# A change to a kernel

A Trainium2 kernel in raw Bass. Each change is traced through the code before it is run; then its result is given, and at the end why.

## The inputs

From the reference program:

~~~python
kernel_name = 'mk_decoder_postln_d1_seqx_r8_7bde76'
~~~

The reference program's inputs, by name, type and shape:

~~~text
x: float32 [8, 128, 512]
ctx_1024: float32 [8, 128, 128]
mask_SxS2_ff0: float32 [128, 128]
L0_attn_in_proj_w: float32 [18560, 512]
L0_attn_conv_w: float32 [10240, 1, 4]
L0_attn_conv_b: float32 [10240]
L0_attn_dt_bias: float32 [128]
L0_attn_A_log: float32 [128]
L0_attn_D: float32 [128]
L0_attn_norm_w: float32 [8192]
L0_attn_out_proj_w: float32 [512, 8192]
L0_ffn_W_gate: float16 [1792, 512]
L0_ffn_W_up: float16 [1792, 512]
L0_ffn_W_down: float16 [512, 1792]
~~~

## The kernel

This version passes the check below. Parts that the changes do not touch are left out, as marked.

~~~python
from contextlib import ExitStack
import numpy as np
import concourse.bass as bass
from concourse import mybir
F32 = mybir.dt.float32
F32R = mybir.dt.float32r
F16 = mybir.dt.float16
BF16 = mybir.dt.bfloat16
ALU = mybir.AluOpType
ACT = mybir.ActivationFunctionType
AX = mybir.AxisListType
P = 128
BATCH = 8
SEQ = 128
HID = 512
TOK = BATCH * SEQ
KD = HID // P
HALF = 512
HB = HALF // SEQ
HEADS = 128
HD = 64
GROUPS = 8
TILES = HEADS * HD // P
TPG = TILES // GROUPS
TPH = 4
TAPS = 4
EPS = 1e-5
NEVER = -3.0e38
WARM = 14
GATE0, HS0, B0, C0, DT0 = 0, TILES, 2 * TILES, 2 * TILES + GROUPS, 2 * TILES + 2 * GROUPS
PER = TPG + 1
STEPS = GROUPS * PER
def holds_bc(s):
    return s % PER == 0
def tile_at(s):
    return s - s // PER - 1
def conv_at(s):
    return 2 * s + 2 * ((s + PER - 1) // PER)
KV = 8
REP = 4
AD = 16
FF = 1792
MT = FF // P
CHUNKS = BATCH * KD
VW = 32
X2_STEPS = (25, 27, 29, 31)
FAR = 3.0e38
def build(nc, x_nat, x_t, w_in, conv_w, conv_b, dt_bias, a_log, d_skip, norm_w, w_out, ctx_nat, ctx_t, attn_mask,
          w_gate, w_up, w_down, out):
    cum_dram = nc.dram_tensor("cum_scratch", [HEADS + 2, 2, HALF], F32).ap()
    ctx = ExitStack()
    with ctx:
        def sem(name):
            return ctx.enter_context(nc.semaphore(name))
        def sb(name, shape, dt, stack=ctx):
            return stack.enter_context(nc.sbuf_tensor(name, shape, dt))
        def bank(name):
            return ctx.enter_context(nc.psum_tensor(name, [P, HALF], F32))
        ps_hs = [bank("ps_hs0"), bank("ps_hs1")]
        ps_gate = [bank("ps_gate0"), bank("ps_gate1")]
# ... lines 61 to 63 left out
        acc = sb("acc", [P, BATCH, HID], F32)
# ... lines 65 to 67 left out
        def sb2(name, shape, dt):
            return sb(name, shape, dt, s2)
# ... lines 70 to 103 left out
        def sb3(name, shape, dt):
            return sb(name, shape, dt, s3)
# ... lines 106 to 122 left out
        att = sb3("att", [P, 2, 256], F32)
        rec = sb3("rec", [P, 2, REP, REP, 1], F32)
        neg_max = sb3("neg_max", [P, 3, 2 * REP], F32)
# ... lines 126 to 132 left out
        pr = [sb3(f"pr{i}", [P, 2 * REP, SEQ], F32) for i in range(2)] + [pr2]
        pr_t = [sb3(f"pr_t{i}", [P, 2, HALF], F32) for i in range(2)] + [pr_t2]
# ... lines 135 to 142 left out
        S = {n: sem(n) for n in (
            "passed", "id_zero", "ident_ok", "ones_ok", "ones_r_ok", "par_in", "x_in", "xt_in0", "xt_in1",
            "xt_in2", "xt_in3", "x_hi_ok", "x_lo_ok",
            "wdt_in", "wdt_hi", "wdt_lo", "ps_dt", "dt_act", "dt_dve", "dt_pool", "a_exp", "dt_tr", "dt_tok_ok", "cum_out",
            "cum_tr", "neg_cum_ok",
            "cb_ps", "cb_sb",
            "w_in0", "w_in1", "w_hi_ok", "w_lo_ok", "hs_ps", "gate_ps", "c_ok", "tap",
            "silu_ok", "sg_ok", "tr_ok", "xdt_ok", "bc_in0", "bc_in1", "bc_ok", "causal", "exp_ok", "m_ok",
            "y_ps", "t_ok", "g_ok", "g_hi_ok", "g_lo_ok", "sq_ok", "sq_add", "wo_in0", "wo_in1", "wo_sc_ok", "wo_hi_ok", "wo_lo_ok",
            "o_ps", "gacc_ok", "ss_ps", "sqs_hi", "sqs_lo", "ss_diag", "half_ok", "ss_half", "rstd_v", "rstd_root", "rstd_inv", "acc_ok",
            "k_in", "v_in", "m3_in", "m3_neg", "v_zero", "v_ones", "v_ok", "kbd_m", "kbd_ok",
            "st1", "mv1", "var1", "root1", "exp_table", "inv1", "eps1", "pow1", "x1_ok", "q_ps", "q_sb",
            "s_ps", "s_max", "p_exp", "pt_ps", "pt_a", "pt_v", "pv_ps", "pvs_ok", "back_ps", "rec_ok", "att_ok",
            "xa_ok", "st2", "mv2", "eps2", "pow2", "x2_ok", "x2_tr", "x2_hi_ok", "x2_lo_ok",
            "wg_in", "wu_in", "wd_in0", "wd_in1", "wd_ok", "gate4_ps", "up4_ps", "sil_ok", "h_ok", "h_hi_ok", "h_lo_ok",
            "dn_ps", "r_ok", "st3", "mv3", "var3", "root3", "inv3", "y_ok", "y_st0", "y_st1",
        )}
        W_IN = [S["w_in0"], S["w_in1"]]
        BC_IN = [S["bc_in0"], S["bc_in1"]]
        WO_IN = [S["wo_in0"], S["wo_in1"]]
        WD_IN = [S["wd_in0"], S["wd_in1"]]
        Y_ST = [S["y_st0"], S["y_st1"]]
        XT_IN = [S[f"xt_in{k}"] for k in range(KD)]
        def need(eng, semaphore, value):
            if value > 0:
                eng.wait_ge(semaphore, value)
        def wait_alone(eng, semaphore, value):
            eng.wait_ge(semaphore, value)
            eng.sem_inc(S["passed"], 1)
        def half(ap, h):
            return ap[:, h * HB:(h + 1) * HB, :]
        def flat(ap):
            return ap.rearrange("p b s -> p (b s)")
        x_raw = g_acc[:, :, :].rearrange("p (k h) s -> p k (h s)", k=KD)
        dt_v, dt_u, dt_w, dt_l = (x_raw[:, k, :] for k in range(KD))
        def mm3(eng, ps, whi, wlo, xhi, xlo, k, n):
            eng.matmul(ps, whi, xhi, start=(k == 0), stop=False)
            eng.matmul(ps, whi, xlo, start=False, stop=False)
            return eng.matmul(ps, wlo, xhi, start=False, stop=(k == n - 1))
        def project(eng, ps, slot, sub, h, ks=range(KD)):
            t0, t1 = h * HALF, (h + 1) * HALF
            for k in ks:
                ins = mm3(eng, ps[:, :], w_hi[slot][:, sub, k, :], w_lo[slot][:, sub, k, :],
                          x_hi[:, k, t0:t1], x_lo[:, k, t0:t1], k, KD)
            return ins
        def tap_ap(ps, h, j):
            src = ps[:, :].rearrange("p (b s) -> p b s", s=SEQ)[:, :, 0:SEQ - j]
            return src, conv[h][:, :, j:SEQ]
        S_PS = (ps_hs, ps_dec)
        LAST_PS = ps_hs + ps_gate + ps_dec + ps_gate
        PV_PS = ps_y[0]
        BACK_PS = ps_y[1]
        block = ctx.enter_context(nc.Block())
        @block.sync
        def _(sp):
            def w_tile(dst, e):
                return sp.dma_start(dst, w_in[e])
            def w_load(s):
                if holds_bc(s):
                    tiles = (B0 + s // PER, C0 + s // PER)
                else:
                    tiles = (HS0 + tile_at(s), GATE0 + tile_at(s))
                for sub in range(2):
                    w_tile(w_raw[s % 2][:, sub], tiles[sub]).then_inc(W_IN[s % 2], 16)
            def cum_load(t, bh):
                src = cum_dram[2 * t:2 * t + 2, bh, :].unsqueeze(0).broadcast_to([P, 2, HALF])
                sp.dma_start(cum_bc[bh][:, :, :], src).then_inc(BC_IN[bh], 16)
# ... lines 210 to 222 left out
            w_load(1)
            sp.dma_start(acc[:, :, :], x_nat.rearrange("(b p) d -> p b d", p=P)).then_inc(S["x_in"], 16)
            for s in range(2):
                sp.wait_ge(S["w_lo_ok"], s + 1)
# ... lines 227 to 261 left out
            sp.wait_ge(S["exp_ok"], 4 * TILES)
            sp.wait_ge(S["k_in"], 16 * 2 * REP)
            sp.dma_start(wg_sb[:, :, :], w_gate).then_inc(S["wg_in"], 16)
            sp.dma_start(wu_sb[:, :, :], w_up).then_inc(S["wu_in"], 16)
# ... lines 266 to 275 left out
        def _(pool):
# ... lines 277 to 282 left out
            def w_lo_part(slot, subs):
                return gp.tensor_tensor(w_lo[slot][:, subs], w_raw[slot][:, subs],
                                        w_hi[slot][:, subs].bitcast(F32), ALU.subtract)
            def split(s):
                slot = s % 2
                wait_alone(pool, W_IN[slot], 32 * (s // 2) + 32)
                if s >= 2:
                    pool.wait_ge(S["gate_ps"], 2 * s - 2)
                gp.tensor_copy(w_hi[slot][:, :], w_raw[slot][:, :]).then_inc(S["w_hi_ok"], 1)
                pool.wait_ge(S["w_hi_ok"], s + 1)
                w_lo_part(slot, slice(0, 2)).then_inc(S["w_lo_ok"], 1)
            def keep_causal(t, bh):
                wait_alone(pool, BC_IN[bh], 16 * t + 16)
                part = cum_bc[bh][:, :, :].rearrange("p e (b s) -> p (e b) s", s=SEQ)
                gp.affine_select(out=part, in_=part, compare_op=ALU.is_ge, fill=NEVER, base=0,
                                 pattern=[[0, 2 * HB], [1, SEQ]], channel_multiplier=-1).then_inc(S["causal"], 1)
            def differences(t, bh):
                if t == 0:
                    pool.wait_ge(S["neg_cum_ok"], bh + 1)
                pool.wait_ge(S["causal"], 2 * t + bh + 1)
                part = cum_bc[bh][:, :, :].rearrange("p e (b s) -> p e b s", s=SEQ)
                start = half(neg_cum, bh)[:, :, 2 * t:2 * t + 2].rearrange("p b e -> p e b").unsqueeze(3)
                gp.tensor_tensor(part, part, start.broadcast_to([P, 2, HB, SEQ]), ALU.add).then_inc(S["bc_ok"], 1)
            def add_square(t, bh):
                wait_alone(pool, S["sq_ok"], 2 * t + bh + 1)
                part = sq_acc[:, bh * HALF:(bh + 1) * HALF]
                if t % TPG == 0:
                    if t:
                        wait_alone(pool, S["ss_ps"], t // TPG)
                    gp.tensor_copy(part, sq_tmp[:, bh, :]).then_inc(S["sq_add"], 1)
                else:
                    pool.wait_ge(S["sq_add"], 2 * t + bh - 1)
                    gp.tensor_tensor(part, part, sq_tmp[:, bh, :], ALU.add).then_inc(S["sq_add"], 1)
            pool.wait_ge(S["ones_ok"], 1)
            gp.tensor_copy(ones_r[:, :], ones[:, :]).then_inc(S["ones_r_ok"], 1)
            gp.memset(minus_half[:, :], -0.5).then_inc(S["half_ok"], 1)
            pool.wait_ge(S["half_ok"], 1)
            def split_squares(g):
                pool.wait_ge(S["sq_add"], 2 * TPG * (g + 1))
                wait_alone(pool, S["o_ps"], 2 * BATCH * (g + 1))
                gp.tensor_copy(g_hi[:, 0, :], sq_acc[:, :]).then_inc(S["sqs_hi"], 1)
                pool.wait_ge(S["sqs_hi"], g + 1)
                gp.tensor_tensor(g_lo[:, 0, :], sq_acc[:, :], g_hi[:, 0, :].bitcast(F32), ALU.subtract)\
                    .then_inc(S["sqs_lo"], 1)
            pool.wait_ge(S["wdt_hi"], 1)
            w_lo_part(1, slice(0, 1)).then_inc(S["wdt_lo"], 1)
            pool.wait_ge(S["w_lo_ok"], 1)
            pool.wait_ge(S["ps_dt"], 2)
# ... lines 331 to 334 left out
            pool.wait_ge(S["dt_act"], 6)
            gp.tensor_tensor(dt_l, dt_l, dt_u, ALU.subtract).then_inc(S["dt_pool"], 1)
            pool.wait_ge(S["dt_pool"], 2)
            gp.tensor_tensor(dt_v, dt_v, dt_l, ALU.add).then_inc(S["dt_pool"], 1)
            pool.wait_ge(S["dt_pool"], 3)
            gp.tensor_scalar(dt_v, dt_v, 100.0, 0.0, ALU.min, ALU.max).then_inc(S["dt_pool"], 1)
            pool.wait_ge(S["dt_pool"], 4)
            gp.tensor_tensor(dt_u, dt_v, a_col[:, 0:1].broadcast_to([P, TOK]), ALU.mult).then_inc(S["dt_pool"], 1)
            pool.wait_ge(S["dt_dve"], 2 + BATCH)
            split(2)
# ... lines 345 to 348 left out
            for s in range(STEPS):
# ... lines 350 to 371 left out
                gp.tensor_tensor(wo_lo[:, j, :], wo_sc[:, t % 2, :], wo_hi[:, j, :].bitcast(F32),
                                 ALU.subtract).then_inc(S["wo_lo_ok"], 1)
            pool.wait_ge(S["gate_ps"], 2 * STEPS)
            gp.memset(v_ext[:, :, :, :], 0.0).then_inc(S["v_zero"], 1)
# ... lines 376 to 380 left out
                             compare_op=ALU.is_ge, fill=0.0, base=AD - 1, pattern=[[64, 2], [AD, REP]],
                             channel_multiplier=-1).then_inc(S["kbd_m"], 1)
            pool.wait_ge(S["kbd_m"], 2)
            gp.tensor_tensor(kbd_mask[:, 0, :], kbd_mask[:, 0, :], kbd_mask[:, 1, :], ALU.add).then_inc(S["kbd_m"], 1)
            pool.wait_ge(S["v_zero"], 1)
            gp.memset(v_ext[:, :, :, AD:AD + 1], 1.0).then_inc(S["v_ones"], 1)
            pool.wait_ge(S["v_ones"], 1)
            wait_alone(pool, S["v_in"], 16)
            gp.tensor_copy(v_ext[:, :, :, 0:AD], v_raw[:, :, :].rearrange("p b (g d) -> p b g d", d=AD))\
                .then_inc(S["v_ok"], 1)
            pool.wait_ge(S["kbd_m"], 3)
            pool.wait_ge(S["k_in"], 16 * 2 * REP)
            def powers(stage, cols):
                pool.wait_ge(S[f"mv{stage}"], cols.stop)
                gp.tensor_scalar(rstd[stage - 1][:, cols], mv[stage - 1][:, cols, 1], EPS, None, ALU.add)\
                    .then_inc(S[f"eps{stage}"], 1)
                pool.wait_ge(S[f"eps{stage}"], 1 + (cols.stop == BATCH))
                gp.tensor_tensor(rstd[stage - 1][:, cols], rstd[stage - 1][:, cols], minus_half[:, cols], ALU.pow)\
                    .then_inc(S[f"pow{stage}"], 1)
            for i in range(CHUNKS):
                need(pool, S["s_ps"], 2 * i - 2)
                gp.tensor_tensor(k_bd[i % 2][:, :, :],
                                 k_rep[:, i // KD, i % KD, :].unsqueeze(1).broadcast_to([P, REP, SEQ]),
                                 kbd_mask[:, 0, :].unsqueeze(2).broadcast_to([P, REP, SEQ]),
                                 ALU.mult).then_inc(S["kbd_ok"], 1)
                if i == 4:
                    powers(1, slice(2, HB))
                if i == 9:
                    powers(1, slice(HB, BATCH))
                if i == 25:
                    powers(2, slice(0, HB))
            pool.wait_ge(S["acc_ok"], BATCH * GROUPS)
            pool.wait_ge(S["o_ps"], 2 * BATCH * GROUPS)
            for m in range(MT):
                wait_alone(pool, WD_IN[m % 2], 16 * (m // 2) + 16)
                gp.tensor_copy(wd_sb[:, m, :], wd_raw[:, m % 2, :]).then_inc(S["wd_ok"], 1)
            powers(2, slice(HB, BATCH))
        @block.scalar
        def _(act):
            sc = nc.scalar
            act.wait_ge(S["wdt_in"], 16)
            sc.activation(w_hi[1][:, 0], w_raw[1][:, 0], ACT.Copy).then_inc(S["wdt_hi"], 1)
            for k in range(KD):
                act.wait_ge(XT_IN[k], 16)
                sc.activation(x_hi[:, k, :], x_raw[:, k, :], ACT.Copy).then_inc(S["x_hi_ok"], 1)
            act.wait_ge(W_IN[0], 32)
            sc.activation(w_hi[0][:, :], w_raw[0][:, :], ACT.Copy).then_inc(S["w_hi_ok"], 1)
            act.wait_ge(S["par_in"], 16 * 7)
            sc.activation(a_col[:, :], a_col[:, :], ACT.Exp).then_inc(S["a_exp"], 1)
            act.wait_ge(S["x_lo_ok"], KD)
            for h in range(2):
# ... lines 432 to 434 left out
            act.wait_ge(S["dt_act"], 2)
            sc.activation(dt_u, dt_u, ACT.Exp, scale=-1.0).then_inc(S["dt_act"], 1)
            for h in range(2):
                sc.activation(dt_v[:, h * HALF:(h + 1) * HALF], ps_y[h][:, :], ACT.Relu, bias=dtb_col[:, :])\
                    .then_inc(S["dt_act"], 1)
            def conv_channels(s, sub):
                if holds_bc(s):
                    return TILES + (0, GROUPS)[sub] + s // PER
                return tile_at(s)
            def first_tap(s, sub, h):
                c = conv_at(s) + 2 * sub + h
                need(act, S["silu_ok"], c - 1)
                if sub:
                    act.wait_ge(S["gate_ps"], 2 * s + h + 1)
                else:
                    act.wait_ge(S["hs_ps"], 2 * s + h + 1)
                at = conv_channels(s, sub)
                sc.activation(flat(conv[h][:, :, :]), (ps_hs, ps_gate)[sub][h][:, :], ACT.Identity,
                              bias=cbias[:, at:at + 1], scale=cw[:, at, TAPS - 1:TAPS]).then_inc(S["c_ok"], 1)
            def slot_free(s, h):
                if s < 2:
                    return
                if holds_bc(s - 2):
                    act.wait_ge(S["cb_ps"], 2 * ((s - 2) // PER) + 2)
                else:
                    act.wait_ge(S["g_ok"], 2 * tile_at(s - 2) + h + 1)
            def silu(s, sub, h):
                c = conv_at(s) + 2 * sub + h
                slot_free(s, h)
                act.wait_ge(S["tap"], 3 * c + 3)
                sc.activation(half((hs, sg)[sub][s % 2], h), conv[h][:, :, :], ACT.Silu).then_inc(S["silu_ok"], 1)
            def gate(s, h):
                slot_free(s, h)
                act.wait_ge(S["gate_ps"], 2 * s + h + 1)
                sc.activation(flat(half(sg[s % 2], h)), ps_gate[h][:, :], ACT.Silu).then_inc(S["sg_ok"], 1)
            def decay(t, q):
                bh, e = q // 2, q % 2
                if e == 0:
                    act.wait_ge(S["bc_ok"], 2 * t + bh + 1)
                if t % TPG == 0 and bh == 0:
                    act.wait_ge(S["cb_sb"], 2 * (t // TPG) + e + 1)
                need(act, S["m_ok"], 4 * t + q - 1)
                sc.activation(ps_dec[e][:, :], cum_bc[bh][:, e, :], ACT.Exp).then_inc(S["exp_ok"], 1)
            def squares(t, bh):
                act.wait_ge(S["g_ok"], 2 * t + bh + 1)
                sc.activation(g_hi[:, t % TPH, bh * HALF:(bh + 1) * HALF], ps_y[bh][:, :], ACT.Copy)\
                    .then_inc(S["g_hi_ok"], 1)
                need(act, S["sq_add"], 2 * t + bh - 1)
                sc.activation(sq_tmp[:, bh, :], ps_y[bh][:, :], ACT.Square).then_inc(S["sq_ok"], 1)
            def root_group(g):
                act.wait_ge(S["rstd_v"], g + 1)
                sc.activation(rstd_g[:, :], rstd_g[:, :], ACT.Sqrt).then_inc(S["rstd_root"], 1)
            first_tap(0, 0, 0)
            act.wait_ge(S["dt_dve"], 1)
            sc.activation(dt_l, dt_w, ACT.Ln).then_inc(S["dt_act"], 1)
            first_tap(0, 0, 1)
            silu(0, 0, 0)
# ... lines 492 to 495 left out
            def scale_out(t):
                act.wait_ge(WO_IN[t % 2], 16 * (t // 2) + 16)
                need(act, S["wo_lo_ok"], t - 1)
                sc.activation(wo_sc[:, t % 2, :], wo_raw[:, t % 2, :], ACT.Copy, scale=nw[:, t:t + 1])\
                    .then_inc(S["wo_sc_ok"], 1)
            for s in range(STEPS):
                more = s + 1 < STEPS
                if s == 0:
# ... lines 504 to 512 left out
                    for h in range(2):
                        act.wait_ge(S["cum_tr"], h + 1)
                        sc.activation(half(neg_cum, h), ps_y[h][:, :].rearrange("p (b h) -> p b h", b=HB), ACT.Copy,
                                      scale=-1.0).then_inc(S["neg_cum_ok"], 1)
                    silu(1, 0, 1)
                    gate(1, 1)
# ... lines 519 to 562 left out
            root_group(GROUPS - 1)
            act.wait_ge(S["gate_ps"], 2 * STEPS)
            def root(stage, n, cols):
                act.wait_ge(S[f"var{stage}"], n + 1)
                part = rstd[stage - 1][:, cols]
                sc.activation(part, part, ACT.Sqrt).then_inc(S[f"root{stage}"], 1)
            def keep_queries(b):
                act.wait_ge(S["q_ps"], b + 1)
                need(act, S["s_ps"], 2 * KD * (b - 1))
                sc.activation(q_t[b % 2][:, :, :].rearrange("p k s -> p (k s)"), PV_PS[:, :], ACT.Copy,
                              scale=-AD ** -0.5).then_inc(S["q_sb"], 1)
            def exponentials(i, par):
                act.wait_ge(S["s_max"], 2 * i + par + 1)
                for r in range(REP):
                    n = par * REP + r
                    e = sc.activation(pr[i % 3][:, n, :], pr[i % 3][:, n, :], ACT.Exp, scale=-1.0,
                                      bias=neg_max[:, i % 3, n:n + 1])
                e.then_inc(S["p_exp"], 1)
            def keep_turned(i):
                act.wait_ge(S["pt_ps"], 2 * i + 1)
                need(act, S["pv_ps"], 2 * (i - 3) + 2)
                sc.activation(pr_t[i % 3][:, 0, :], ps_gate[0][:, :], ACT.Copy).then_inc(S["pt_a"], 1)
            def keep_values(n):
                act.wait_ge(S["pv_ps"], 4 * n + 4)
                need(act, S["back_ps"], n - 1)
                sc.activation(pvs[n % 2][:, :], PV_PS[:, :], ACT.Copy).then_inc(S["pvs_ok"], 1)
            def x2_high(b, ps):
                act.wait_ge(S["x2_tr"], b + 1)
                sc.activation(x2_hi[:, :, b * SEQ:(b + 1) * SEQ], ps[:, :].rearrange("p (k s) -> p k s", k=KD),
                              ACT.Copy).then_inc(S["x2_hi_ok"], 1)
            root(1, 0, slice(0, 2))
            keep_queries(0)
            sc.activation(rstd[2][:, 0:1], ones[:, 0:1], ACT.Exp).then_inc(S["exp_table"], 1)
            act.wait_ge(S["g_ok"], 2 * TILES)
            for i in range(1, CHUNKS + 3):
                if 0 <= i - 3 < CHUNKS:
                    keep_turned(i - 3)
                if i % KD == 1 and 1 < i // KD + 1 < BATCH:
                    keep_queries(i // KD + 1)
                if i - 1 < CHUNKS:
                    exponentials(i - 1, 0)
                if i in X2_STEPS:
                    x2_high(X2_STEPS.index(i), BACK_PS)
                if i % 2 == 0 and i >= 6:
                    keep_values((i - 6) // 2)
                if i - 1 < CHUNKS:
                    exponentials(i - 1, 1)
                if i == 1:
                    keep_queries(1)
            def hidden(hf, m):
                i = hf * MT + m
                act.wait_ge(S["gate4_ps"], i + 1)
                need(act, S["h_ok"], i - 1)
                sc.activation(sil[:, i % 2, :], ps_hs[i % 2][:, :], ACT.Silu).then_inc(S["sil_ok"], 1)
                act.wait_ge(S["h_ok"], i + 1)
                sc.activation(h_hi[:, m, :], h_f[:, i % 2, :], ACT.Copy).then_inc(S["h_hi_ok"], 1)
            for hf in range(2):
                for m in range(MT):
# ... lines 621 to 628 left out
        def _(dve):
# ... lines 630 to 637 left out
            def taps(s, sub, h):
                c = conv_at(s) + 2 * sub + h
                at = TILES + (0, GROUPS)[sub] + s // PER if holds_bc(s) else tile_at(s)
                dve.wait_ge(S["c_ok"], c + 1)
                for n in range(1, TAPS):
                    src, dst = tap_ap((ps_hs, ps_gate)[sub][h], h, n)
                    if n > 1:
                        dve.wait_ge(S["tap"], 3 * c + n - 1)
                    v.scalar_tensor_tensor(out=dst, in0=src, scalar=cw[:, at, TAPS - 1 - n:TAPS - n], in1=dst,
                                           op0=ALU.mult, op1=ALU.add).then_inc(S["tap"], 1)
            def keep_cb(g, bh):
                dve.wait_ge(S["cb_ps"], 2 * g + bh + 1)
                need(dve, S["m_ok"], 4 * TPG * g)
                v.tensor_copy(flat(half(cb, bh)), ps_dec[bh][:, :]).then_inc(S["cb_sb"], 1)
            def add_group(g, b):
                need(dve, S["acc_ok"], BATCH * (g - 1) + b + 1)
                v.scalar_tensor_tensor(out=acc[:, b, :], in0=g_acc[:, b, :], scalar=rstd_g[:, b:b + 1],
                                       in1=acc[:, b, :], op0=ALU.mult, op1=ALU.add).then_inc(S["acc_ok"], 1)
            def invert_group(g):
                dve.wait_ge(S["rstd_root"], g + 1)
                v.reciprocal(rstd_g[:, :], rstd_g[:, :]).then_inc(S["rstd_inv"], 1)
                dve.wait_ge(S["rstd_inv"], g + 1)
            def scale_dt(t, r):
                dve.wait_ge(S["tr_ok"], 2 * t + r + 1)
                if t == 0:
                    dve.wait_ge(S["dt_tok_ok"], r + 1)
                v.tensor_tensor(
                    half(xdt, r).rearrange("p b (e d) -> p b e d", e=2),
                    ps_gate[r][:, :].rearrange("p (b e d) -> p b e d", b=HB, e=2),
                    half(dt_tok, r)[:, :, 2 * t:2 * t + 2].unsqueeze(3).broadcast_to([P, HB, 2, HD]),
                    ALU.mult).then_inc(S["xdt_ok"], 1)
            def decay(t, q):
                dve.wait_ge(S["exp_ok"], 4 * t + q + 1)
                v.tensor_tensor(flat(m_sb[:, q]), ps_dec[q % 2][:, :], flat(half(cb, q // 2)), ALU.mult)\
                    .then_inc(S["m_ok"], 1)
            def combine(t, bh):
                slot = (t + t // TPG + 1) % 2
                dve.wait_ge(S["y_ps"], 2 * t + bh + 1)
                y = ps_y[bh][:, :]
                v.scalar_tensor_tensor(out=y, in0=flat(half(hs[slot], bh)), scalar=d_col[:, t:t + 1], in1=y,
                                       op0=ALU.mult, op1=ALU.add).then_inc(S["t_ok"], 1)
                dve.wait_ge(S["t_ok"], 2 * t + bh + 1)
                dve.wait_ge(S["sg_ok"], 2 * t + bh + 1)
                v.tensor_tensor(y, y, flat(half(sg[slot], bh)), ALU.mult).then_inc(S["g_ok"], 1)
            def g_low(t, bh):
                dve.wait_ge(S["g_hi_ok"], 2 * t + bh + 1)
                dve.wait_ge(S["sq_ok"], 2 * t + bh + 1)
                cols = slice(bh * HALF, (bh + 1) * HALF)
                v.tensor_tensor(g_lo[:, t % TPH, cols], ps_y[bh][:, :], g_hi[:, t % TPH, cols].bitcast(F32),
                                ALU.subtract).then_inc(S["g_lo_ok"], 1)
            dve.wait_ge(S["dt_act"], 3)
            v.tensor_scalar(dt_w, dt_u, 1.0, None, ALU.add).then_inc(S["dt_dve"], 1)
            dve.wait_ge(S["dt_dve"], 1)
            v.scalar_tensor_tensor(out=dt_u, in0=dt_w, scalar=-1.0, in1=dt_u, op0=ALU.add, op1=ALU.subtract)\
# ... lines 692 to 703 left out
            def group_variance(g):
                dve.wait_ge(S["ss_ps"], g)
                for b in range(BATCH):
                    cols = slice(b % HB * SEQ, (b % HB + 1) * SEQ)
                    v.tensor_tensor_reduce(out=sq_tmp[:, b // HB, cols], in0=ps_y[b // HB][:, cols], in1=ident[:, :],
                                           scale=1.0, scalar=0.0, op0=ALU.mult, op1=ALU.add,
                                           accum_out=rstd_g[:, b:b + 1]).then_inc(S["ss_diag"], 1)
                dve.wait_ge(S["ss_diag"], BATCH * g)
                v.tensor_scalar(rstd_g[:, :], rstd_g[:, :], 1.0 / (TPG * P), EPS, ALU.mult, ALU.add)\
                    .then_inc(S["rstd_v"], 1)
# ... lines 714 to 791 left out
            g_low(TILES - 1, 1)
            def row_stats(stage, b):
                v.bn_stats(stats[stage - 1][:, b, :], acc[:, b, :]).then_inc(S[f"st{stage}"], 1)
                dve.wait_ge(S[f"st{stage}"], b + 1)
                v.bn_aggr(mv[stage - 1][:, b, :], stats[stage - 1][:, b, :]).then_inc(S[f"mv{stage}"], 1)
            def variances(stage, n, cols):
                dve.wait_ge(S[f"mv{stage}"], cols.stop)
                v.tensor_scalar(rstd[stage - 1][:, cols], mv[stage - 1][:, cols, 1], EPS, None, ALU.add)\
                    .then_inc(S[f"var{stage}"], 1)
            def inverses(stage, n, cols):
                dve.wait_ge(S[f"root{stage}"], n + 1)
                v.reciprocal(rstd[stage - 1][:, cols], rstd[stage - 1][:, cols]).then_inc(S[f"inv{stage}"], 1)
                dve.wait_ge(S[f"inv{stage}"], n + 1)
            def normed(stage, b, dst):
                return v.tensor_scalar(dst, acc[:, b, :], mv[stage - 1][:, b, 0:1], rstd[stage - 1][:, b:b + 1],
                                       ALU.subtract, ALU.mult)
# ... lines 808 to 811 left out
            def first_part(b):
                add_group(GROUPS - 1, b)
            def second_part(b):
                dve.wait_ge(S["o_ps"], BATCH * (2 * GROUPS - 1) + b + 1)
                dve.wait_ge(S["acc_ok"], BATCH * (GROUPS - 1) + b + 1)
                v.scalar_tensor_tensor(out=acc[:, b, :], in0=LAST_PS[b][:, :], scalar=rstd_g[:, b:b + 1],
                                       in1=acc[:, b, :], op0=ALU.mult, op1=ALU.add).then_inc(S["gacc_ok"], 1)
            def first_stats(b):
                dve.wait_ge(S["gacc_ok"], BATCH * (2 * GROUPS - 1) + b + 1)
                row_stats(1, b)
# ... lines 822 to 842 left out
            inverses(1, 0, first_two)
            normed(1, 0, acc[:, 0, :]).then_inc(S["x1_ok"], 1)
            for b in range(3, 5):
                first_part(b)
                second_part(b)
            normed(1, 1, acc[:, 1, :]).then_inc(S["x1_ok"], 1)
            first_part(5)
            second_part(5)
# ... lines 851 to 853 left out
            dve.wait_ge(S["tr_ok"], 2 * TILES)
            def masked(i, par):
                dve.wait_ge(S["s_ps"], 2 * i + par + 1)
                need(dve, S["pt_ps"], 2 * (i - 3) + par + 1)
                for r in range(REP):
                    n = par * REP + r
                    last = v.tensor_tensor_reduce(
                        out=pr[i % 3][:, n, :], in0=S_PS[i % 2][par][:, r * SEQ:(r + 1) * SEQ], in1=mask_sb[:, :],
                        scale=1.0, scalar=FAR, op0=ALU.add, op1=ALU.min, accum_out=neg_max[:, i % 3, n:n + 1])
                last.then_inc(S["s_max"], 1)
            def keep_turned(i):
                dve.wait_ge(S["pt_ps"], 2 * i + 2)
                need(dve, S["pv_ps"], 2 * (i - 3) + 2)
                v.tensor_copy(pr_t[i % 3][:, 1, :], ps_gate[1][:, :]).then_inc(S["pt_v"], 1)
            def attended(b, o):
                n = 2 * b + o
                heads = BACK_PS[:, :].rearrange("p (r j d) -> p r j d", r=REP, d=VW)
                dve.wait_ge(S["back_ps"], n + 1)
                v.reciprocal(rec[:, o], heads[:, :, :, AD:AD + 1]).then_inc(S["rec_ok"], 1)
                dve.wait_ge(S["rec_ok"], n + 1)
                need(dve, S["xa_ok"], n - 1)
                v.tensor_tensor(att[:, o, :].rearrange("p (j r d) -> p r j d", r=REP, d=AD), heads[:, :, :, 0:AD],
                                rec[:, o].broadcast_to([P, REP, REP, AD]), ALU.mult).then_inc(S["att_ok"], 1)
                dve.wait_ge(S["att_ok"], n + 1)
                cols = slice(o * 256, (o + 1) * 256)
                v.tensor_tensor(acc[:, b, cols], acc[:, b, cols], att[:, o, :], ALU.add).then_inc(S["xa_ok"], 1)
            def batch_done(b):
                attended(b, 1)
                dve.wait_ge(S["xa_ok"], 2 * b + 2)
                row_stats(2, b)
            def x2_low(b, ps):
                dve.wait_ge(S["x2_hi_ok"], b + 1)
                cols = slice(b * SEQ, (b + 1) * SEQ)
                v.tensor_tensor(x2_lo[:, :, cols], ps[:, :].rearrange("p (k s) -> p k s", k=KD), x2_hi[:, :, cols],
                                ALU.subtract).then_inc(S["x2_lo_ok"], 1)
            for i in range(CHUNKS + 3):
                if i >= 3:
                    keep_turned(i - 3)
                if i < CHUNKS:
                    masked(i, 0)
                    if i == 0:
                        second_part(6)
                        first_part(7)
                    masked(i, 1)
                    if i == 0:
                        second_part(7)
                    if i in X2_STEPS:
                        x2_low(X2_STEPS.index(i), BACK_PS)
                if i + 2 < BATCH:
                    first_stats(i + 2)
                if i % 2 == 0 and i >= 8:
                    n = (i - 8) // 2
                    if n % 2:
                        batch_done(n // 2)
                    else:
                        attended(n // 2, 0)
                if (i + 1) % KD == 0 and (i + 1) // KD + 1 < BATCH:
                    b = (i + 1) // KD + 1
                    dve.wait_ge(S["pow1"], 1 + b // HB)
                    normed(1, b, acc[:, b, :]).then_inc(S["x1_ok"], 1)
                if i == 23:
                    dve.wait_ge(S["pow2"], 1)
                if i + 2 in X2_STEPS:
                    b = X2_STEPS.index(i + 2)
                    normed(2, b, acc[:, b, :]).then_inc(S["x2_ok"], 1)
            dve.wait_ge(S["kbd_ok"], CHUNKS)
            dve.wait_ge(S["o_ps"], 2 * BATCH * GROUPS)
            dve.wait_ge(S["wo_lo_ok"], TILES)
            for hf in range(2):
                for m in range(MT):
                    i = hf * MT + m
                    dve.wait_ge(S["sil_ok"], i + 1)
                    dve.wait_ge(S["up4_ps"], i + 1)
                    need(dve, S["h_lo_ok"], i - 1)
                    v.tensor_tensor(h_f[:, i % 2, :], sil[:, i % 2, :], ps_dec[i % 2][:, :], ALU.mult)\
                        .then_inc(S["h_ok"], 1)
                    dve.wait_ge(S["h_hi_ok"], i + 1)
                    if i == 10:
                        dve.wait_ge(S["pv_ps"], 2 * CHUNKS)
                    v.tensor_tensor(h_lo[:, m, :], h_f[:, i % 2, :], h_hi[:, m, :].bitcast(F32), ALU.subtract)\
                        .then_inc(S["h_lo_ok"], 1)
                    if hf:
                        continue
                    if m == 0:
                        attended(BATCH - 1, 0)
                    if m == 2:
                        batch_done(BATCH - 1)
                    if m == 4:
                        dve.wait_ge(S["pow2"], 2)
                    if m in (4, 5):
                        for b in range(2 * m - 4, 2 * m - 2):
                            normed(2, b, acc[:, b, :]).then_inc(S["x2_ok"], 1)
                    if 6 <= m < 6 + HB:
                        x2_low(m - 6 + HB, ps_gate[m % 2])
                for n in range(hf * HB, hf * HB + HB):
                    dve.wait_ge(S["dn_ps"], n + 1)
                    dve.wait_ge(S["x2_ok"], n + 1)
                    if n == BATCH - 1:
                        for c in range(2):
                            cols = slice(c * HID // 2, (c + 1) * HID // 2)
                            dve.wait_ge(S["dn_ps"], n + c + 1)
                            v.tensor_tensor(acc[:, n, cols], acc[:, n, cols], ps_gate[c][:, cols], ALU.add)\
                                .then_inc(S["r_ok"], 1)
                            dve.wait_ge(S["r_ok"], n + c + 1)
                            v.bn_stats(half_stats[:, c, :], acc[:, n, cols]).then_inc(S["st3"], 1)
                        dve.wait_ge(S["st3"], n + 2)
                        v.bn_aggr(mv[2][:, n, :], half_stats[:, :, :]).then_inc(S["mv3"], 1)
                    else:
                        v.tensor_tensor(acc[:, n, :], acc[:, n, :], ps_y[n % 2][:, :], ALU.add).then_inc(S["r_ok"], 1)
                        dve.wait_ge(S["r_ok"], n + 1)
                        row_stats(3, n)
# ... lines 965 to 969 left out
        def _(pe):
            def heads(s, h):
                project(pe, ps_hs[h], s % 2, 0, h).then_inc(S["hs_ps"], 1)
            def gates(s, h):
                project(pe, ps_gate[h], s % 2, 1, h).then_inc(S["gate_ps"], 1)
            def free_hs(s):
                pe.wait_ge(S["tap"], 3 if s == 0 else 3 * conv_at(s) + 6)
            def free_gate(s, h):
                if holds_bc(s):
                    pe.wait_ge(S["tap"], 3 * (conv_at(s) + 2 + h) + 3)
                elif h == 0:
                    pe.wait_ge(S["xdt_ok"], 2 * tile_at(s) + 2)
            def cb_products(s):
                g = s // PER
                for bh in range(2):
                    pe.wait_ge(S["silu_ok"], conv_at(s) + 2 + bh + 1)
                    need(pe, S["m_ok"], 4 * TPG * g)
                    for b in range(bh * HB, (bh + 1) * HB):
                        mm = pe.matmul(ps_dec[bh][:, (b % HB) * SEQ:(b % HB + 1) * SEQ], hs[s % 2][:, b, :],
                                       sg[s % 2][:, b, :], start=True, stop=True)
                    mm.then_inc(S["cb_ps"], 1)
            def turn_all(src, done):
                for h in range(2):
                    for b in range(HB):
                        at = (h * HB + b) * SEQ
                        mm = pe.transpose(ps_y[h][:, b * P:(b + 1) * P], src[:, at:at + SEQ], ident[:, :])
                    mm.then_inc(S[done], 1)
            def transposes(s):
                t = tile_at(s)
                pe.wait_ge(S["silu_ok"], conv_at(s) + 2)
                pe.wait_ge(S["sg_ok"], 2 * t + 2)
                for r in range(2):
                    for b in range(HB):
                        mm = pe.transpose(ps_gate[r][:, b * P:(b + 1) * P], hs[s % 2][:, r * HB + b, :], ident[:, :])
                    mm.then_inc(S["tr_ok"], 1)
# ... lines 1005 to 1020 left out
            def out_products(b, j, ps):
                cols = slice(b * SEQ, (b + 1) * SEQ)
                pe.matmul(ps, g_hi[:, j, cols], wo_hi[:, j, :], start=(j == 0), stop=False)
                pe.matmul(ps, g_hi[:, j, cols], wo_lo[:, j, :], start=False, stop=False)
                return pe.matmul(ps, g_lo[:, j, cols], wo_hi[:, j, :], start=False, stop=(j == TPH - 1))
            def square_sums(g):
                pe.wait_ge(S["sqs_lo"], g + 1)
                pe.wait_ge(S["ones_r_ok"], 1)
                for h in range(2):
                    cols = slice(h * HALF, (h + 1) * HALF)
                    pe.matmul(ps_y[h][:, :], ones_r[:, :], g_hi[:, 0, cols], start=True, stop=False)
                    mm = pe.matmul(ps_y[h][:, :], ones_r[:, :], g_lo[:, 0, cols], start=False, stop=True)
                mm.then_inc(S["ss_ps"], 1)
# ... lines 1034 to 1067 left out
            def last_products(batches, ns):
                for b in batches:
                    for n in ns:
                        mm = out_products(b, n, LAST_PS[b][:, :])
                        if n == TPH - 1:
                            mm.then_inc(S["o_ps"], 1)
            def earlier_squares(t):
                pe.wait_ge(S["sq_add"], 2 * t)
                pe.wait_ge(S["m_ok"], 4 * t + 4)
                for h in range(2):
                    pe.matmul(ps_dec[h][:, :], ones[:, :], sq_acc[:, h * HALF:(h + 1) * HALF], start=True, stop=False)
            def last_squares(t):
                for h in range(2):
                    pe.wait_ge(S["sq_ok"], 2 * t + h + 1)
                    pe.matmul(ps_dec[h][:, :], ones[:, :], sq_tmp[:, h, :], start=False, stop=True)\
                        .then_inc(S["ss_half"], 1)
# ... lines 1084 to 1148 left out
            def turn_queries(b):
                pe.wait_ge(S["x1_ok"], b + 1)
                need(pe, S["q_sb"], b)
                need(pe, S["pvs_ok"], 2 * b - 4)
                for k in range(KD):
                    mm = pe.transpose(PV_PS[:, k * P:(k + 1) * P], acc[:, b, k * P:(k + 1) * P], ident[:, :])
                mm.then_inc(S["q_ps"], 1)
            def scores(i):
                b, c = i // KD, i % KD
                pe.wait_ge(S["q_sb"], b + 1)
                pe.wait_ge(S["kbd_ok"], i + 1)
                need(pe, S["s_max"], 2 * (i - 2) + 2)
                for par in range(2):
                    rows = slice(64 * par, 64 * par + 64)
                    pe.matmul(S_PS[i % 2][par][:, :], q_t[b % 2][rows, c, :],
                              k_bd[i % 2][rows, :, :].rearrange("p r t -> p (r t)"), start=True, stop=True)\
                        .then_inc(S["s_ps"], 1)
            def turn_probs(i):
                for par in range(2):
                    pe.wait_ge(S["p_exp"], 2 * i + par + 1)
                    need(pe, S[("pt_a", "pt_v")[par]], i)
                    for r in range(REP):
                        mm = pe.transpose(ps_gate[par][:, r * SEQ:(r + 1) * SEQ], pr[i % 3][:, par * REP + r, :],
                                          ident[:, :])
                    mm.then_inc(S["pt_ps"], 1)
            def values(n):
                need(pe, S["pvs_ok"], n)
                if n % 2 == 0:
                    pe.wait_ge(S["q_sb"], min(n // 2 + 3, BATCH))
                pe.wait_ge(S["pt_a"], 2 * n + 2)
                pe.wait_ge(S["pt_v"], 2 * n + 2)
                b = n // 2
                for j in range(KD):
                    i = 2 * n + j // 2
                    pe.matmul(PV_PS[VW * j:VW * (j + 1), :], v_ext[:, b, KD * (n % 2) + j, :], pr_t[i % 3][:, j % 2, :],
                              start=True, stop=True).then_inc(S["pv_ps"], 1)
            def turn_values(n):
                pe.wait_ge(S["pvs_ok"], n + 1)
                i = 2 * n + 6
                if i + 1 in X2_STEPS:
                    pe.wait_ge(S["x2_hi_ok"], X2_STEPS.index(i + 1) + 1)
                    pe.wait_ge(S["x2_lo_ok"], X2_STEPS.index(i + 1) + 1)
                else:
                    need(pe, S["att_ok"], n)
                for r in range(REP):
                    mm = pe.transpose(BACK_PS[:, r * SEQ:(r + 1) * SEQ], pvs[n % 2][:, r * SEQ:(r + 1) * SEQ], ident[:, :])
                mm.then_inc(S["back_ps"], 1)
            def turn_x2(b, ps):
                pe.wait_ge(S["x2_ok"], b + 1)
                for k in range(KD):
                    mm = pe.transpose(ps[:, k * P:(k + 1) * P], acc[:, b, k * P:(k + 1) * P], ident[:, :])
                mm.then_inc(S["x2_tr"], 1)
            def hidden_part(hf, m, w, ps, done):
                i = hf * MT + m
                need(pe, S["h_ok"], i - 1)
                for k in range(KD):
                    for part, x2 in enumerate((x2_hi, x2_lo)):
                        mm = pe.matmul(ps[i % 2][:, :], w[:, m, k * P:(k + 1) * P],
                                       x2[:, k, hf * HALF:(hf + 1) * HALF],
                                       start=(k == 0 and part == 0), stop=(k == KD - 1 and part == 1))
                mm.then_inc(S[done], 1)
# ... lines 1210 to 1236 left out
            def hidden(hf, m):
                hidden_part(hf, m, wg_sb, ps_hs, "gate4_ps")
                hidden_part(hf, m, wu_sb, ps_dec, "up4_ps")
# ... lines 1240 to 1290 left out
def kernel(x, ctx_1024, mask_SxS2_ff0, L0_attn_in_proj_w, L0_attn_conv_w, L0_attn_conv_b, L0_attn_dt_bias, L0_attn_A_log,
# ... lines 1292 to 1294 left out
    def lay(a):
        return np.ascontiguousarray(a)
# ... lines 1297 to 1317 left out
    args = [nc.dram_tensor(name, a.shape, mybir.dt.from_np(a.dtype), kind="ExternalInput").ap()
            for name, a in arrays.items()]
    out = nc.dram_tensor("out", [BATCH, SEQ, HID], F32, kind="ExternalOutput").ap()
# ... lines 1321 to 1324 left out
~~~

## The check

Each version is built for the chip and then run in the instruction-level simulator with its race detector on. The run must end, and the outputs must be finite and agree with the reference within bounds. A version can fail by a data race, a semaphore race, a deadlock, NaN or inf, wrong values, a read of memory that it has not written, or a refusal by the build. The simulator fills memory that was never written with NaN and refuses most reads of bytes that still belong to an earlier tile.

## Change 1, to the kernel above

~~~diff
--- before.py
+++ after.py
@@ -152,7 +152,7 @@
             "o_ps", "gacc_ok", "ss_ps", "sqs_hi", "sqs_lo", "ss_diag", "half_ok", "ss_half", "rstd_v", "rstd_root", "rstd_inv", "acc_ok",
             "k_in", "v_in", "m3_in", "m3_neg", "v_zero", "v_ones", "v_ok", "kbd_m", "kbd_ok",
             "st1", "mv1", "var1", "root1", "exp_table", "inv1", "eps1", "pow1", "x1_ok", "q_ps", "q_sb",
-            "s_ps", "s_max", "p_exp", "pt_ps", "pt_a", "pt_v", "pv_ps", "pvs_ok", "back_ps", "rec_ok", "att_ok",
+            "s_ps", "s_max", "sub_ok", "p_exp", "pt_ps", "pt_a", "pt_v", "pv_ps", "pvs_ok", "back_ps", "rec_ok", "att_ok",
             "xa_ok", "st2", "mv2", "eps2", "pow2", "x2_ok", "x2_tr", "x2_hi_ok", "x2_lo_ok",
             "wg_in", "wu_in", "wd_in0", "wd_in1", "wd_ok", "gate4_ps", "up4_ps", "sil_ok", "h_ok", "h_hi_ok", "h_lo_ok",
             "dn_ps", "r_ok", "st3", "mv3", "var3", "root3", "inv3", "y_ok", "y_st0", "y_st1",
@@ -390,13 +390,23 @@
                 .then_inc(S["v_ok"], 1)
             pool.wait_ge(S["kbd_m"], 3)
             pool.wait_ge(S["k_in"], 16 * 2 * REP)
-            def powers(stage, cols):
+            def powers(stage, n, cols):
                 pool.wait_ge(S[f"mv{stage}"], cols.stop)
                 gp.tensor_scalar(rstd[stage - 1][:, cols], mv[stage - 1][:, cols, 1], EPS, None, ALU.add)\
                     .then_inc(S[f"eps{stage}"], 1)
-                pool.wait_ge(S[f"eps{stage}"], 1 + (cols.stop == BATCH))
+                pool.wait_ge(S[f"eps{stage}"], n + 1)
                 gp.tensor_tensor(rstd[stage - 1][:, cols], rstd[stage - 1][:, cols], minus_half[:, cols], ALU.pow)\
                     .then_inc(S[f"pow{stage}"], 1)
+            def add_attended(n):
+                b, o = n // 2, n % 2
+                pool.wait_ge(S["att_ok"], n + 1)
+                cols = slice(o * 256, (o + 1) * 256)
+                gp.tensor_tensor(acc[:, b, cols], acc[:, b, cols], att[:, o, :], ALU.add).then_inc(S["xa_ok"], 1)
+            def less_max(i):
+                pool.wait_ge(S["s_max"], 2 * i + 2)
+                part = pr[i % 3][:, REP:2 * REP, :]
+                gp.tensor_tensor(part, part, neg_max[:, i % 3, REP:2 * REP].unsqueeze(2).broadcast_to([P, REP, SEQ]),
+                                 ALU.subtract).then_inc(S["sub_ok"], 1)
             for i in range(CHUNKS):
                 need(pool, S["s_ps"], 2 * i - 2)
                 gp.tensor_tensor(k_bd[i % 2][:, :, :],
@@ -404,17 +414,27 @@
                                  kbd_mask[:, 0, :].unsqueeze(2).broadcast_to([P, REP, SEQ]),
                                  ALU.mult).then_inc(S["kbd_ok"], 1)
                 if i == 4:
-                    powers(1, slice(2, HB))
+                    powers(1, 0, slice(2, HB))
                 if i == 9:
-                    powers(1, slice(HB, BATCH))
-                if i == 25:
-                    powers(2, slice(0, HB))
+                    powers(1, 1, slice(HB, BATCH))
+                if i == 20:
+                    powers(2, 0, slice(0, 2))
+                if i == 27:
+                    powers(2, 1, slice(2, HB))
+                if i >= 2:
+                    less_max(i - 2)
+                if i % 2 == 0 and i >= 10:
+                    add_attended((i - 10) // 2)
+            less_max(CHUNKS - 2)
+            less_max(CHUNKS - 1)
+            for n in range(CHUNKS // 2 - 5, 2 * BATCH):
+                add_attended(n)
             pool.wait_ge(S["acc_ok"], BATCH * GROUPS)
             pool.wait_ge(S["o_ps"], 2 * BATCH * GROUPS)
             for m in range(MT):
                 wait_alone(pool, WD_IN[m % 2], 16 * (m // 2) + 16)
                 gp.tensor_copy(wd_sb[:, m, :], wd_raw[:, m % 2, :]).then_inc(S["wd_ok"], 1)
-            powers(2, slice(HB, BATCH))
+            powers(2, 2, slice(HB, BATCH))
         @block.scalar
         def _(act):
             sc = nc.scalar
@@ -572,9 +592,14 @@
                 sc.activation(q_t[b % 2][:, :, :].rearrange("p k s -> p (k s)"), PV_PS[:, :], ACT.Copy,
                               scale=-AD ** -0.5).then_inc(S["q_sb"], 1)
             def exponentials(i, par):
-                act.wait_ge(S["s_max"], 2 * i + par + 1)
+                if par:
+                    act.wait_ge(S["sub_ok"], i + 1)
+                    part = pr[i % 3][:, REP:2 * REP, :].rearrange("p r t -> p (r t)")
+                    sc.activation(part, part, ACT.Exp, scale=-1.0).then_inc(S["p_exp"], 1)
+                    return
+                act.wait_ge(S["s_max"], 2 * i + 1)
                 for r in range(REP):
-                    n = par * REP + r
+                    n = r
                     e = sc.activation(pr[i % 3][:, n, :], pr[i % 3][:, n, :], ACT.Exp, scale=-1.0,
                                       bias=neg_max[:, i % 3, n:n + 1])
                 e.then_inc(S["p_exp"], 1)
@@ -582,6 +607,11 @@
                 act.wait_ge(S["pt_ps"], 2 * i + 1)
                 need(act, S["pv_ps"], 2 * (i - 3) + 2)
                 sc.activation(pr_t[i % 3][:, 0, :], ps_gate[0][:, :], ACT.Copy).then_inc(S["pt_a"], 1)
+            def keep_turned_too(i):
+                act.wait_ge(S["pt_ps"], 2 * i + 2)
+                need(act, S["pt_v"], i)
+                need(act, S["pv_ps"], 2 * (i - 3) + 2)
+                sc.activation(pr_t[i % 3][:, 1, :], ps_gate[1][:, :], ACT.Copy).then_inc(S["pt_v"], 1)
             def keep_values(n):
                 act.wait_ge(S["pv_ps"], 4 * n + 4)
                 need(act, S["back_ps"], n - 1)
@@ -601,6 +631,8 @@
                     keep_queries(i // KD + 1)
                 if i - 1 < CHUNKS:
                     exponentials(i - 1, 0)
+                if i >= 4 and i % 2 == 0:
+                    keep_turned_too(i - 3)
                 if i in X2_STEPS:
                     x2_high(X2_STEPS.index(i), BACK_PS)
                 if i % 2 == 0 and i >= 6:
@@ -863,6 +895,7 @@
                 last.then_inc(S["s_max"], 1)
             def keep_turned(i):
                 dve.wait_ge(S["pt_ps"], 2 * i + 2)
+                need(dve, S["pt_v"], i)
                 need(dve, S["pv_ps"], 2 * (i - 3) + 2)
                 v.tensor_copy(pr_t[i % 3][:, 1, :], ps_gate[1][:, :]).then_inc(S["pt_v"], 1)
             def attended(b, o):
@@ -874,11 +907,7 @@
                 need(dve, S["xa_ok"], n - 1)
                 v.tensor_tensor(att[:, o, :].rearrange("p (j r d) -> p r j d", r=REP, d=AD), heads[:, :, :, 0:AD],
                                 rec[:, o].broadcast_to([P, REP, REP, AD]), ALU.mult).then_inc(S["att_ok"], 1)
-                dve.wait_ge(S["att_ok"], n + 1)
-                cols = slice(o * 256, (o + 1) * 256)
-                v.tensor_tensor(acc[:, b, cols], acc[:, b, cols], att[:, o, :], ALU.add).then_inc(S["xa_ok"], 1)
             def batch_done(b):
-                attended(b, 1)
                 dve.wait_ge(S["xa_ok"], 2 * b + 2)
                 row_stats(2, b)
             def x2_low(b, ps):
@@ -887,7 +916,7 @@
                 v.tensor_tensor(x2_lo[:, :, cols], ps[:, :].rearrange("p (k s) -> p k s", k=KD), x2_hi[:, :, cols],
                                 ALU.subtract).then_inc(S["x2_lo_ok"], 1)
             for i in range(CHUNKS + 3):
-                if i >= 3:
+                if i >= 3 and (i - 3) % 2 == 0:
                     keep_turned(i - 3)
                 if i < CHUNKS:
                     masked(i, 0)
@@ -903,16 +932,15 @@
                     first_stats(i + 2)
                 if i % 2 == 0 and i >= 8:
                     n = (i - 8) // 2
-                    if n % 2:
-                        batch_done(n // 2)
-                    else:
-                        attended(n // 2, 0)
+                    attended(n // 2, n % 2)
+                if i % KD == 3 and i >= 11:
+                    batch_done((i - 11) // KD)
                 if (i + 1) % KD == 0 and (i + 1) // KD + 1 < BATCH:
                     b = (i + 1) // KD + 1
                     dve.wait_ge(S["pow1"], 1 + b // HB)
                     normed(1, b, acc[:, b, :]).then_inc(S["x1_ok"], 1)
-                if i == 23:
-                    dve.wait_ge(S["pow2"], 1)
+                if i in (23, 27):
+                    dve.wait_ge(S["pow2"], 1 + (i == 27))
                 if i + 2 in X2_STEPS:
                     b = X2_STEPS.index(i + 2)
                     normed(2, b, acc[:, b, :]).then_inc(S["x2_ok"], 1)
@@ -937,9 +965,11 @@
                     if m == 0:
                         attended(BATCH - 1, 0)
                     if m == 2:
+                        attended(BATCH - 1, 1)
+                    if m == 3:
                         batch_done(BATCH - 1)
                     if m == 4:
-                        dve.wait_ge(S["pow2"], 2)
+                        dve.wait_ge(S["pow2"], 3)
                     if m in (4, 5):
                         for b in range(2 * m - 4, 2 * m - 2):
                             normed(2, b, acc[:, b, :]).then_inc(S["x2_ok"], 1)
~~~

### Trace

1. The hunks, in order.
 - The semaphore list gains `sub_ok`.
 - Pool: `powers` takes an explicit `n`. `add_attended` does the `acc += att` step and raises `xa_ok`. `less_max` edits `pr[i % 3]` rows 4..7 and raises `sub_ok`.
 - Pool loop: `powers(2, ...)` is split into columns 0:2 at i=20, 2:4 at i=27 and 4:8 at the end. `less_max(i - 2)` and `add_attended((i - 10) // 2)` are added, with tails after the loop.
 - Scalar: `exponentials` with par 1 becomes one activation after `sub_ok`. `keep_turned_too` copies `ps_gate[1]` into `pr_t[..][:, 1]` for odd chunks and raises `pt_v`.
 - Vector: `keep_turned` waits on `pt_v` and runs for even chunks only. `attended` loses its add and `batch_done` loses its `attended` call.
 - Vector loop: `attended(n // 2, n % 2)` runs at even i>=8, `batch_done((i - 11) // KD)` at `i % KD == 3 and i >= 11`, and `pow2` waits at i=23 and i=27.
 - Hidden phase: `attended(BATCH - 1, 1)` at m=2, `batch_done(BATCH - 1)` at m=3, `pow2` wait of 3 at m=4.

2. Is the arithmetic of `less_max` the same? `masked` writes the sum of `S_PS` and `mask_sb` into `pr`, and its minimum, started from FAR, into `neg_max`. The old activation gave exp(-x + min). The new path stores x - min, then takes exp(-(x - min)). At x = min = 3.0e38 the difference is 0 in both. The values agree.

3. Are the `less_max` operands legal and written? `pr` and `neg_max` are used as SBUF tensors and `S_PS` is not touched, which matters because the Trainium skill's PSUM page bars GpSimd from PSUM. Rows 4..7 of chunk i come from `masked(i, 1)`, and `pool.wait_ge(S["s_max"], 2 * i + 2)` covers them. The overwrite by `masked(i+3, 1)` waits `pt_ps` >= 2i+2, which follows `p_exp`, which follows `sub_ok`. The subtraction is done before that overwrite starts.

4. Can `pt_v`, now raised by two engines, be met by the wrong increment? Vector's chunk 0 raises it to 1. Scalar's loop trip i=4 runs `keep_turned_too(1)`, needs `pt_v` >= 1, and raises it to 2. Vector's trip 5 takes chunk 2 and needs 2. In the middle, Scalar trip 18 takes chunk 15 and needs 15. The last, Scalar trip 34, takes chunk 31, needs 31 and gives 32. Each increment waits for the previous one, so the count names one chunk. On `ps_gate[1]`, `turn_probs(i)` waits `pt_v` >= i before writing the bank, and the reader waits `pt_ps` >= 2i+2. `pr_t` reuse waits `pv_ps` >= 2(i-3)+2. No two engines overlap on that bank here.

5. Is `acc[:, b]` ordered for Pool's add? The earlier writer is `normed(1, b)`, raising `x1_ok`. `turn_queries` waits on it and reads `acc`; `q_ps`, `q_sb`, `s_ps` and the later attention chain lead to `att_ok`, on which `add_attended` waits. Reuse of `att[:, o]` waits `xa_ok` >= n-1, so add n-2 is done. That ordering holds through the chain.

6. Can the loop's new cross-engine waits form a cycle? Vector trip 11 runs `batch_done(0)` and needs `xa_ok` >= 2. Add n=1 sits at Pool trip 12, behind `kbd_ok` (needs `s_ps` >= 22, chunk 10) and `less_max(10)` (needs `masked(10)`). Vector passed both at trip 10, and `attended(0, 1)` also ran at trip 10. For b = 0 to 4, `batch_done(b)` at trip 4b+11 needs Pool trip 4b+12, which needs `masked(4b+10)`; for b = 5 the add is in Pool's tail behind `less_max(31)`, and `masked(31)` runs earlier in Vector's trip 31. For Scalar, `exponentials(i-1, 1)` needs `less_max(i-1)` at Pool trip i+1, or in Pool's tail for the last two chunks. Pool's add n at trip 2n+10 (n = 0 to 10) needs `attended` at Vector trip 2n+8, whose values come through Scalar's `keep_values(n)` at trip 2n+6, behind `exponentials(2n+4, 1)` and so Pool trip 2n+6. Each wait points backwards. The PE's main order is partly left out, so its interleaving is not claimed.

7. Do the `powers` stages arrive? Pool trip 20 needs `mv2` >= 2, from `batch_done(1)` at Vector trip 15. Pool trip 27 needs 4, from `batch_done(3)` at trip 23, which needs Pool trip 24. Vector's `pow2` waits (1 at trip 23, 2 at trip 27) match `normed(2, b)` for b=0,1 and b=2,3. `eps2` waits are n+1 = 1, 2, 3. The first two stages are met.

8. Counts of adds and attends. In Pool's loop even i from 10 to 30 gives n=0..10, and the tail `range(CHUNKS // 2 - 5, 2 * BATCH)` gives 11..15, so 16 in all. Vector's `range(CHUNKS + 3)` is 0..34, and even i from 8 to 34 gives n=0..13; m=0 and m=2 give 14 and 15. All 16 pair up.

9. Does `batch_done` cover all eight batches? The trips with `i % KD == 3 and i >= 11` below 35 are 11, 15, 19, 23, 27, 31, giving b = 0, 1, 2, 3, 4, 5. Batch 6 would need i=35, but the last trip is 34. Before the change trip 34 had n=13, odd, and ran `batch_done(6)`. The hidden phase calls only `batch_done(BATCH - 1)`, b=7. Between the loop and the hidden phase stand only waits on `kbd_ok`, `o_ps` and `wo_lo_ok`, all printed. No call takes b=6.

10. Following that gap: at hf=0, m=3, Vector runs `batch_done(7)`. The `xa_ok` >= 16 wait can be met. `row_stats(2, 7)` issues `bn_stats`, raising `st2` from 6 to 7. Then `dve.wait_ge(S[f"st{stage}"], b + 1)` asks for 8. Stage 2's statistics are produced only by `row_stats(2, b)` in `batch_done`, on this same queue, so nothing later can raise it. Vector stops there.

11. The consequence spreads. Pool's `powers(2, 2, slice(HB, BATCH))` waits `mv2` >= 8 with only 6 reached. `pow2` never reaches 3, and `h_ok` stops, holding Scalar's `hidden` and the PE's `hidden_part`. Batch 6's unwritten `mv` row is never consumed, because Pool blocks first, so no read of it comes ahead of the stall.

12. Weighing: the two-engine `pt_v`, the moved add and `less_max` are ordered by printed waits. The missing `batch_done(6)` is certain on every schedule and leaves Vector waiting for `st2` = 8 with 7 available. The forecast is a hang in the early hidden phase.

Verdict before the run: it deadlocks (chance of passing: 2 in 100).

### Result

The version deadlocked.

~~~text
DeadlockException: Deadlock detected!
simulate(): machine quiescent with 41 timeline(s) still parked — deadlock:
  core 0 I-10733: parked on SemWait { wait: SyncWait { sync_type: semaphore, id: 203, ant_name: Some("st2"), wait_mode: sem_ge_imm, wait_value: Some(8), wait_reg: None }, receive_overhead_ns: 7 }
  core 0 I-19540: parked on SemWait { wait: SyncWait { sync_type: semaphore, id: 219, ant_name: Some("h_ok"), wait_mode: sem_ge_imm, wait_value: Some(5), wait_reg: None }, receive_overhead_ns: 29 }
~~~

## Trying a fix

Steps 9 and 10 found it: `st2` wait 8 is `row_stats(2, 7)`, one short without `batch_done(6)`; `h_ok` wait 5 follows, because Vector stops at m=3 after four. Only two of 41 parked timelines are printed. The missing call belongs between loop and m=3.

~~~diff
--- before.py
+++ after.py
@@ -965,4 +965,6 @@
                     if m == 0:
                         attended(BATCH - 1, 0)
+                    if m == 1:
+                        batch_done(BATCH - 2)
                     if m == 2:
                         attended(BATCH - 1, 1)
~~~

At m=1 the call needs `xa_ok` >= 14. `attended` 12 and 13 ran at trips 32 and 34, so Pool's tail can supply it. Then `st2` and `mv2` reach 7 and, at m=3, 8; `pow2` reaches 3. No new semaphore or space is used. The remaining risk is a later fault that the hang hid, likely in left-out hidden-phase or output lines; it looks small, because the phase is otherwise nearly unchanged. Chance of passing: 88 in 100.

The patched version passed the check.

The pass confirms that the missing call was the fault and that no further fault shows in the simulator; it was not run on a chip. The patch cures it: batch 6's statistics are computed, not a wait loosened. No part of the change is given up, though Vector's queue now holds an `xa_ok` wait between its m=1 and m=2 work. The printed lines just after the loop are another place for the call.

## Why change 1 failed

The rule is in the code: `row_stats` waits `dve.wait_ge(S[f"st{stage}"], b + 1)`, a running count, so batch b's statistics need every earlier batch to have raised it. Before the change, each odd n called `batch_done`, so the calls followed the attends. A chip would hang too: the Trainium skill's page on debugging hangs lists unsatisfiable semaphore waits as a cause.

The trace in hindsight. Step 9 decided it by running the loop trips, step 10 gave the exact wait, and both hold. Step 6 left the PE's interleaving unclaimed because those lines are left out; the patched version keeps them, adds only the one call, and ends without a deadlock in the simulator. That run also reports no race for the two-engine `pt_v`, Pool's add or `less_max`, which settles nothing about the chip.

To carry over. When a per-batch call moves to another trip of a software-pipelined loop, list the indices it receives from the first to the last trip and in the epilogue, and check that each batch appears once, above all where a wait counts batches.
